# A change to a kernel

A Trainium2 kernel in Tile. Each change is traced through the code before it is run; then its result is given, and at the end why.

## The reference

~~~python
import numpy as np
import jax
import jax.numpy as jnp
def _softmax(x, axis=-1):
    return jax.nn.softmax(x, axis=axis)
def _gelu(x):
    return jax.nn.gelu(x, approximate=True)
def _silu(x):
    return jax.nn.silu(x)
def _sigmoid(x):
    return jax.nn.sigmoid(x)
def _layernorm(x, axis=-1, eps=1e-05):
    m = jnp.mean(x, axis=axis, keepdims=True)
    v = jnp.var(x, axis=axis, keepdims=True)
    return (x - m) / jnp.sqrt(v + eps)
def _scatter_add(tgt, idx, src, axis=0):
    return tgt.at[idx].add(src)
def _segment_sum(src, seg, n):
    return jax.ops.segment_sum(src, seg, n)
kernel_name = 'mk_cond_resid_d1_seqx_r4_8c6c49'
def setup_inputs(seed: int=0):
    np.random.seed(seed)
    _w = jnp.asarray
    def _rec_inputs():
        import jax
        import jax.numpy as jnp
        _rk = jax.random.key(seed)
        x = -0.0002928 + 1 * jax.random.normal(jax.random.fold_in(_rk, 1), (64, 64, 256), jnp.float32)
        _lenS = 64 - jax.random.randint(jax.random.fold_in(_rk, 7), (64,), 0, max(1, 64 // 4) + 1, jnp.int32)
        _lenS2 = 64 - jax.random.randint(jax.random.fold_in(_rk, 8), (64,), 0, max(1, 64 // 4) + 1, jnp.int32)
        cond_256 = -0.106481 + 1.03144 * jax.random.normal(jax.random.fold_in(_rk, 11), (64, 64), jnp.float32)
        return (x, cond_256)
    x, cond_256 = _rec_inputs()
    def _L0_cond_setup():
        import jax, jax.numpy as jnp
        import numpy as np
        TOP_K = 2
        EPS = 1e-06
        B, S, H, G, E, M = (2, 512, 256, 64, 8, 512)
        key = jax.random.key(seed)
        ks = jax.random.split(key, 16)
        s_h = 1.0 / np.sqrt(H)
        s_g = 1.0 / np.sqrt(G)
        s_m = 1.0 / np.sqrt(M)
        return {'x': jax.random.normal(ks[0], (B, S, H), jnp.float32), 'genre_embed': jax.random.normal(ks[1], (B, 1, G), jnp.float32), 'rms_w': jnp.ones((H,), jnp.float32), 'wg_W': jax.random.normal(ks[2], (H, E), jnp.float32) * s_h, 'wg_b': jnp.zeros((E,), jnp.float32), 'gg_W': jax.random.normal(ks[3], (G, E), jnp.float32) * s_g, 'gg_b': jnp.zeros((E,), jnp.float32), 'W1': jax.random.normal(ks[4], (E, H, M), jnp.float32) * s_h, 'b1': jnp.zeros((E, M), jnp.float32), 'W2': jax.random.normal(ks[5], (E, M, M), jnp.float32) * s_m, 'b2': jnp.zeros((E, M), jnp.float32), 'W3': jax.random.normal(ks[6], (E, M, H), jnp.float32) * s_m, 'b3': jnp.zeros((E, H), jnp.float32)}
    _L0_cond_all = _L0_cond_setup()
    _L0_cond_in = {k: v for k, v in _L0_cond_all.items() if k in ('rms_w', 'wg_W', 'wg_b', 'gg_W', 'gg_b', 'W1', 'b1', 'W2', 'b2', 'W3', 'b3')}
    del _L0_cond_all
    return {'x': x, 'cond_256': cond_256, 'L0_cond_rms_w': _L0_cond_in['rms_w'], 'L0_cond_wg_W': _L0_cond_in['wg_W'], 'L0_cond_wg_b': _L0_cond_in['wg_b'], 'L0_cond_gg_W': _L0_cond_in['gg_W'], 'L0_cond_gg_b': _L0_cond_in['gg_b'], 'L0_cond_W1': _L0_cond_in['W1'], 'L0_cond_b1': _L0_cond_in['b1'], 'L0_cond_W2': _L0_cond_in['W2'], 'L0_cond_b2': _L0_cond_in['b2'], 'L0_cond_W3': _L0_cond_in['W3'], 'L0_cond_b3': _L0_cond_in['b3']}
def reference(x, cond_256, L0_cond_rms_w, L0_cond_wg_W, L0_cond_wg_b, L0_cond_gg_W, L0_cond_gg_b, L0_cond_W1, L0_cond_b1, L0_cond_W2, L0_cond_b2, L0_cond_W3, L0_cond_b3):
    import jax
    import jax.numpy as jnp
    def _L0_cond_ref(x, genre_embed, rms_w, wg_W, wg_b, gg_W, gg_b, W1, b1, W2, b2, W3, b3):
        import jax, jax.numpy as jnp
        import numpy as np
        TOP_K = 2
        EPS = 1e-06
        E = W1.shape[0]
        var = jnp.mean(x * x, axis=-1, keepdims=True)
        xn = rms_w * (x * jax.lax.rsqrt(var + EPS))
        gate = xn @ wg_W + wg_b + (genre_embed @ gg_W + gg_b)
        gate_w = jax.nn.softmax(gate, axis=-1)
        topk_w, topk_i = jax.lax.top_k(gate_w, TOP_K)
        cw = jnp.sum(jax.nn.one_hot(topk_i, E, dtype=x.dtype) * topk_w[..., None], axis=-2)
        h1 = jax.nn.relu(jnp.einsum('bsh,ehm->bsem', x, W1) + b1)
        h2 = jax.nn.relu(jnp.einsum('bsem,emn->bsen', h1, W2) + b2)
        out_e = jnp.einsum('bsen,enh->bseh', h2, W3) + b3
        return jnp.einsum('bseh,bse->bsh', out_e, cw)
    x = x + _L0_cond_ref(x, cond_256[:, None, :], L0_cond_rms_w, L0_cond_wg_W, L0_cond_wg_b, L0_cond_gg_W, L0_cond_gg_b, L0_cond_W1, L0_cond_b1, L0_cond_W2, L0_cond_b2, L0_cond_W3, L0_cond_b3)
    return x
_drawn_inputs = setup_inputs
def setup_inputs(seed=0):
    import zlib
    import numpy as np
    out = dict(_drawn_inputs(seed))
    spreads = {'L0_cond_rms_w': (1.0, 0.2),
     'L0_cond_wg_b': (0.0, 0.1),
     'L0_cond_gg_b': (0.0, 0.1),
     'L0_cond_b1': (0.0, 0.32),
     'L0_cond_b2': (0.0, 0.1),
     'L0_cond_b3': (0.0, 0.1)}
    factors = {}
    for name, (base, spread) in spreads.items():
        noise = np.random.default_rng([zlib.crc32(name.encode()), seed]).standard_normal(out[name].shape)
        drawn = base * np.exp(spread * noise) if base else spread * noise
        out[name] = jnp.asarray(drawn.astype(out[name].dtype))
    for name, factor in factors.items():
        out[name] = (out[name] * factor).astype(out[name].dtype)
    return out
~~~

## The kernel

This version passes the check below.

~~~python
from contextlib import ExitStack
import concourse.bass as bass
import concourse.tile as tile
from concourse import mybir
from concourse.bass import ts
from concourse.masks import make_identity
from concourse._compat import with_exitstack
F32 = mybir.dt.float32
F16 = mybir.dt.float16
I32 = mybir.dt.int32
AF = mybir.ActivationFunctionType
ALU = mybir.AluOpType
AX = mybir.AxisListType
EPS = 1e-6
BIG = 3.0e38
@with_exitstack
def kernel_body(
    ctx: ExitStack,
    tc: tile.TileContext,
    x: bass.AP,
    cond: bass.AP,
    rms_w: bass.AP,
    wg_W: bass.AP,
    wg_b: bass.AP,
    gg_W: bass.AP,
    gg_b: bass.AP,
    W1: bass.AP,
    b1: bass.AP,
    W2: bass.AP,
    b2: bass.AP,
    W3: bass.AP,
    b3: bass.AP,
    out: bass.AP,
):
    nc = tc.nc
    V = nc.vector
    P = 128
    B, S, H = x.shape
    G = cond.shape[1]
    E, _, M = W1.shape
    NT = B * S
    NI = NT // P
    TPB = 4
    NG = NI // TPB
    HC = H // P
    MC = M // P
    REP = P // B
    TOPK = 2
    NA = 8
    GA = NA // TPB
    NB = NI - NA
    BT = 128
    NPAIR = NT * TOPK
    NREST = (NPAIR - TOPK * BT + E * (BT - 1)) // BT
    NSURE = (NPAIR - E * BT) // BT
    GC = 16
    NCH = TOPK * NI // GC
    xrows = x.rearrange("b s h -> (b s) h")
    orows = out.rearrange("b s h -> (b s) h")
    xr = xrows.rearrange("(p i) h -> p i h", p=P)
    our = orows.rearrange("(p i) h -> p i h", p=P)
    cwdA = tc.dram_tile([NT, E], F32, name="cwdA")
    cwdR = tc.dram_tile([NT, E], F32, name="cwdR")
    const = ctx.enter_context(tc.tile_pool(name="const", bufs=1))
    wall = ctx.enter_context(tc.tile_pool(name="wall", bufs=1))
    psum = ctx.enter_context(tc.tile_pool(name="psum", bufs=1, space=bass.MemoryType.PSUM))
    PB = [psum.tile([P, 512], F32, tag=f"pb{k}", name=f"pb{k}") for k in range(8)]
    def buf(pool, shape, name, dt=F32):
        return pool.tile(shape, dt, tag=name, name=name)
    rings = {}
    def ring(pool, shape, tag, bufs, b, dt=F32):
        if tag not in rings:
            rings[tag] = [buf(pool, shape, f"{tag}_{k}", dt) for k in range(bufs)]
        return rings[tag][b % bufs]
    rwT = const.tile([P, HC], F32, name="rwT")
    nc.scalar.dma_start(rwT, rms_w.rearrange("(c p) -> p c", p=P))
    wg_in = const.tile([P, HC, E], F32, name="wg_in")
    nc.scalar.dma_start(wg_in, wg_W.rearrange("(c p) e -> p c e", p=P))
    cond_sb = const.tile([B, G], F32, name="cond_sb")
    nc.scalar.dma_start(cond_sb, cond)
    gg_sb = const.tile([G + 2, E], F32, name="gg_sb")
    nc.scalar.dma_start(gg_sb[0:G, :], gg_W)
    nc.scalar.dma_start(gg_sb[G : G + 1, :], gg_b.unsqueeze(0))
    nc.scalar.dma_start(gg_sb[G + 1 : G + 2, :], wg_b.unsqueeze(0))
    vecs = const.tile([2 * E * MC, P], F32, name="vecs")
    b3_sb = const.tile([P, E, H], F32, name="b3_sb")
    w1a = wall.tile([P, E, HC, M], F32, name="w1a")
    w2a = wall.tile([P, E, MC, M], F32, name="w2a")
    w3a = wall.tile([P, E, MC, H], F32, name="w3a")
    big = wall.tile([P, NG - GA, TPB, H], F32, name="big")
    bigf = big.rearrange("p j k h -> p (j k h)")
    hid = wall.tile([P, 4, MC, BT], F32, name="hid")
    ident = const.tile([P, P], F32, name="ident")
    make_identity(nc, ident)
    ones = const.tile([P, P], F32, name="ones")
    nc.gpsimd.memset(ones, 1.0)
    rank = const.tile([P, E], F32, name="rank")
    nc.gpsimd.iota(rank, [[-1, E]], base=E, channel_multiplier=0, allow_small_or_imprecise_dtypes=True)
    tri = const.tile([P, P], F32, name="tri")
    nc.gpsimd.affine_select(
        out=tri, in_=ones, pattern=[[1, P]], compare_op=ALU.is_gt, fill=0.0, base=0, channel_multiplier=-1
    )
    seg = const.tile([P, E, NB], F32, name="seg")
    nc.gpsimd.memset(seg, 1.0)
    nc.gpsimd.memset(seg[:, :, 0:1], 0.0)
    segA = const.tile([P, E, NA], F32, name="segA")
    nc.gpsimd.memset(segA, 1.0)
    nc.gpsimd.memset(segA[:, :, 0:1], 0.0)
    iotx = const.tile([P, P, GC], F16, name="iotx")
    nc.gpsimd.iota(iotx, [[1, P], [0, GC]], base=0, channel_multiplier=0, allow_small_or_imprecise_dtypes=True)
    iot = const.tile([P, NREST], F32, name="iot")
    nc.gpsimd.iota(iot, [[1, NREST]], base=0, channel_multiplier=0, allow_small_or_imprecise_dtypes=True)
    OFFA = NT // 2 - 4
    assert OFFA % NI >= NA
    toka = const.tile([P, NA], F32, name="toka")
    nc.gpsimd.iota(toka, [[1, NA]], base=-OFFA, channel_multiplier=NI, allow_small_or_imprecise_dtypes=True)
    tokc = const.tile([P, NI], F32, name="tokc")
    nc.gpsimd.iota(tokc, [[1, NI]], base=-NT // 2, channel_multiplier=NI, allow_small_or_imprecise_dtypes=True)
    tokv = const.tile([P, NI], F32, name="tokv")
    tok16 = const.tile([P, NI], F16, name="tok16")
    idxA = const.tile([P, E], I32, name="idxA")
    idxR = const.tile([P, NREST], I32, name="idxR")
    ebt = const.tile([P, NREST], I32, name="ebt")
    nex = const.tile([P, 1], I32, name="nex")
    vT = const.tile([P, 2, E, MC], F32, name="vT")
    xin = [big[:, j % (NG - GA)] for j in range(NG)]
    def load_x(j):
        nc.sync.dma_start(xin[j], xr[:, ts(j, TPB), :])
    gx = ctx.enter_context(tc.tile_pool(name="gx", bufs=1))
    def t2(name, n, dt=F32):
        return buf(gx, [P, n], name, dt)
    def t3(name, n):
        return buf(gx, [P, n, E], name)
    def te(name, dt=F32):
        return buf(gx, [P, E], name, dt)
    cw8B = t3("cw8B", NI)
    warm, ggate = te("warm"), te("ggate")
    wg_sb = buf(gx, [P, HC, 32], "wg_sb")
    condT = buf(gx, [G + 2, B, REP], "condT")
    ss = t2("ss", NI)
    graw = t3("graw", NI)
    gTs = buf(gx, [P, TPB * P], "gTs")
    ohA = buf(gx, [P, P, GC], "hotA", F16)
    sqs = {"A": buf(gx, [P, H], "sqA", F16), "V": buf(gx, [P, H], "sqV", F16)}
    TB = [PB[k] for k in (0, 1, 2, 5)]
    def squares(i, eng):
        xi = xin[i // TPB][:, i % TPB, :]
        if eng == "A":
            nc.scalar.activation(sqs[eng], xi, AF.Square, accum_out=ss[:, i : i + 1])
        else:
            V.tensor_tensor_reduce(sqs[eng], xi, xi, 1.0, 0.0, ALU.mult, ALU.add, ss[:, i : i + 1])
    def turn(j, c, n, eng):
        tp, xTc = TB[n], hid[:, n].rearrange("p c t -> p (c t)")
        for k in range(TPB):
            nc.tensor.transpose(tp[:, ts(k, P)], xin[j][:, k, ts(c, P)], ident)
        if eng == "V":
            V.tensor_copy(xTc, tp)
        else:
            nc.scalar.copy(xTc, tp)
    def gates(c, bufs):
        for q, n in enumerate(bufs):
            nc.tensor.matmul(
                PB[3][32 * q : 32 * q + 32, :],
                lhsT=wg_sb[:, c, :],
                rhs=hid[:, n].rearrange("p c t -> p (c t)"),
                start=(c == 0),
                stop=(c == HC - 1),
            )
    def upright(nq):
        R = 32 * nq
        nc.scalar.copy(gTs[0:R, :], PB[3][0:R, :])
        gtp = PB[4][:, 0 : TPB * R].rearrange("p (k r) -> p k r", k=TPB)
        for k in range(TPB):
            nc.tensor.transpose(gtp[:, k], gTs[0:R, ts(k, P)], ident[0:R, 0:R])
        return gtp.rearrange("p k (q e) -> p q k e", q=nq)[:, :, :, 0:E]
    class Part:
        def __init__(self, z, i0, i1):
            self.i0, self.i1, self.n, self.z = i0, i1, i1 - i0, z
            n = self.n
            self.t = {a: t2(f"{a}{z}", n) for a in ("var", "root", "y", "t", "rstd", "m1", "m2", "top", "den", "d2")}
            self.gate, self.w = t3(f"gate{z}", n), t3(f"w{z}", n)
            self.oh, self.pr = (buf(gx, [P, TOPK, n, E], f"{a}{z}") for a in ("oh", "pr"))
            self.inc = buf(gx, [P, E, n], f"inc{z}")
            self.seg = segA if z == "A" else seg
            self.off = PB[6][:, 128 : 128 + 2 * E].rearrange("p (a e) -> p a e", a=2)
            self.cw8 = cw8B[:, i0:i1, :] if z == "B" else t3("cw8A", n)
        def over_e(self, t):
            return t.unsqueeze(2).to_broadcast([P, self.n, E])
        def over_i(self, t):
            return t.unsqueeze(1).to_broadcast([P, self.n, E])
        def norm(self):
            var, root, y, t, rstd = (self.t[a] for a in ("var", "root", "y", "t", "rstd"))
            V.tensor_scalar(var, ss[:, self.i0 : self.i1], 1.0 / H, EPS, ALU.mult, ALU.add)
            nc.scalar.activation(root, var, AF.Sqrt)
            V.reciprocal(y, root)
            V.tensor_tensor(t, var, y, ALU.mult)
            V.tensor_tensor(t, t, y, ALU.mult)
            V.tensor_scalar(t, t, -0.5, 1.5, ALU.mult, ALU.add)
            V.tensor_tensor(rstd, y, t, ALU.mult)
        def choose(self, raw):
            m1, m2, top = (self.t[a] for a in ("m1", "m2", "top"))
            gate, left, rstd = self.gate, self.pr[:, 0], self.t["rstd"]
            if raw is None:
                V.tensor_tensor(gate, graw[:, self.i0 : self.i1, :], self.over_e(rstd), ALU.mult)
            else:
                q = raw.shape[1]
                V.tensor_tensor(
                    gate.rearrange("p (q k) e -> p q k e", q=q),
                    raw,
                    self.over_e(rstd).rearrange("p (q k) e -> p q k e", q=q),
                    ALU.mult,
                )
            yield
            V.tensor_tensor(gate, gate, self.over_i(ggate), ALU.add)
            yield
            for k, (g, m) in enumerate(((gate, m1), (left, m2))):
                sc = self.oh[:, k]
                V.tensor_reduce(m, g, AX.X, ALU.max)
                yield
                if k == 0:
                    nc.gpsimd.tensor_tensor(self.w, gate, self.over_e(m1), ALU.subtract)
                V.tensor_tensor(sc, g, self.over_e(m), ALU.is_equal)
                yield
                V.tensor_tensor(sc, sc, self.over_i(rank), ALU.mult)
                yield
                V.tensor_reduce(top, sc, AX.X, ALU.max)
                yield
                V.tensor_tensor(sc, sc, self.over_e(top), ALU.is_equal)
                yield
                if k == 0:
                    V.scalar_tensor_tensor(left, sc, -BIG, gate, ALU.mult, ALU.add)
                    yield
        def count(self):
            mask = self.pr[:, 1].rearrange("p i e -> p (i e)").rearrange("p (e i) -> p e i", e=E)
            V.tensor_tensor(mask.rearrange("p e i -> p i e"), self.oh[:, 0], self.oh[:, 1], ALU.add)
            V.tensor_tensor_scan(
                self.inc.rearrange("p e i -> p (e i)"),
                self.seg.rearrange("p e i -> p (e i)"),
                mask.rearrange("p e i -> p (e i)"),
                0.0,
                ALU.mult,
                ALU.add,
            )
        def totals(self):
            cnt = self.inc[:, :, self.n - 1]
            nc.tensor.matmul(self.off[:, 0, :], lhsT=tri, rhs=cnt, start=True, stop=True)
            nc.tensor.matmul(self.off[:, 1, :], lhsT=ones, rhs=cnt, start=True, stop=True)
        def pick(self, dst, vals):
            V.tensor_tensor(self.pr, vals.unsqueeze(1).to_broadcast([P, TOPK, self.n, E]), self.oh, ALU.mult)
            with nc.allow_low_precision(reason="one term of the sum is not 0, and ranks are exact"):
                V.tensor_reduce(dst, self.pr, AX.X, ALU.add)
        def exps(self):
            d2 = self.t["d2"]
            nc.scalar.activation(self.w, self.w, AF.Exp)
            V.tensor_tensor(d2, self.t["m2"], self.t["m1"], ALU.subtract)
            nc.scalar.activation(d2, d2, AF.Exp)
        def weights(self):
            den, d2 = self.t["den"], self.t["d2"]
            V.tensor_reduce(den, self.w, AX.X, ALU.add)
            V.reciprocal(den, den)
            V.tensor_tensor(d2, d2, den, ALU.mult)
        def spread(self, cwd, cw8, i0):
            nc.gpsimd.tensor_tensor(self.cw8, self.oh[:, 0], self.over_e(self.t["den"]), ALU.mult)
            nc.gpsimd.tensor_tensor(self.w, self.oh[:, 1], self.over_e(self.t["d2"]), ALU.mult)
            nc.gpsimd.tensor_tensor(self.cw8, self.cw8, self.w, ALU.add)
            nc.gpsimd.dma_start(cwd.rearrange("(p i) e -> p i e", p=P)[:, i0 : i0 + cw8.shape[1], :], cw8)
    pA, pB = Part("A", 0, NA), Part("B", NA, NI)
    lo16A = t2("lo16A", GC, F16)
    mvA = buf(gx, [P, GC, E], "mvA", F16)
    totA = te("totA")
    sa, sb = t2("sa", NREST), t2("sb", NREST)
    def load_weights(e):
        nc.sync.dma_start(w1a[:, e], W1[e].rearrange("(c p) m -> p c m", p=P))
        nc.sync.dma_start(w2a[:, e], W2[e].rearrange("(c p) n -> p c n", p=P))
        nc.sync.dma_start(w3a[:, e], W3[e].rearrange("(c p) h -> p c h", p=P))
    fills = []
    def first_part():
        nc.scalar.activation(warm, ones[:, 0:E], AF.Sqrt)
        V.memset(wg_sb, 0.0)
        V.memset(condT[G : G + 2, :, :], 1.0)
        nc.gpsimd.memset(cw8B, 0.0)
        nc.gpsimd.dma_start(cwdA.rearrange("(p i) e -> p i e", p=P)[:, NA:NI, :], cw8B[:, NA:NI, :])
        for j in range(NG - GA):
            nc.sync.dma_start(xin[j], xr[:, ts(j, TPB), :])
        nc.sync.dma_start(vecs[0 : E * MC, :], b1.rearrange("e (c p) -> (e c) p", p=P))
        nc.sync.dma_start(vecs[E * MC : 2 * E * MC, :], b2.rearrange("e (c p) -> (e c) p", p=P))
        cps = PB[6][0:G, 0:B]
        nc.tensor.transpose(cps, cond_sb, ident[:B, :B])
        for c in range(HC):
            V.tensor_scalar(wg_sb[:, c, 0:E], wg_in[:, c, :], rwT[:, c : c + 1], None, ALU.mult)
        for q in range(REP):
            V.tensor_copy(condT[0:G, :, q], cps)
        turn(0, 0, 0, "V")
        turn(0, 1, 1, "A")
        gps = PB[6][:, 64 : 64 + E]
        nc.tensor.matmul(gps, lhsT=condT.rearrange("g b r -> g (b r)"), rhs=gg_sb, start=True, stop=True)
        for i in range(TPB):
            squares(i, "VVAA"[i])
        turn(1, 0, 2, "V")
        turn(1, 1, 3, "A")
        for i in range(TPB):
            squares(TPB + i, "VVAA"[i])
        V.tensor_copy(ggate, gps)
        gates(0, (0, 2))
        gates(1, (1, 3))
        pA.norm()
        raw = upright(GA)
        for j in range(NG - GA, NG):
            nc.sync.dma_start(xin[j], xr[:, ts(j, TPB), :])
        load_weights(0)
        load_weights(1)
        fills.append(nc.sync.dma_start(our[:, 0:NA, :], xr[:, 0:NA, :]))
        load_weights(2)
        nc.sync.dma_start(b3_sb, b3.unsqueeze(0).to_broadcast([P, E, H]))
        for e in range(3, E):
            load_weights(e)
        fills.append(nc.sync.dma_start(our[:, NA:NI, :], xr[:, NA:NI, :]))
        for q in range(4):
            turn(GA + q, 0, q, "A")
        gates(0, range(4))
        for _ in pA.choose(raw):
            pass
        pA.count()
        for q in range(2):
            turn(GA + q, 1, q, "A")
        pA.totals()
        slot = pA.gate
        V.scalar_tensor_tensor(
            slot, pA.inc.rearrange("p e i -> p i e"), -1.0, pA.over_i(pA.off[:, 0, :]), ALU.add, ALU.add
        )
        pA.pick(lo16A.rearrange("p (k i) -> p k i", k=TOPK), slot)
        V.tensor_tensor(ohA, iotx, lo16A.unsqueeze(1).to_broadcast([P, P, GC]), ALU.is_equal)
        V.tensor_tensor(
            mvA.rearrange("p (k i) e -> p k i e", k=TOPK),
            pA.oh,
            toka.unsqueeze(1).unsqueeze(3).to_broadcast([P, TOPK, NA, E]),
            ALU.mult,
        )
        V.tensor_copy(totA, pA.off[:, 1, :])
        for q in range(2, 4):
            turn(GA + q, 1, q, "A")
        gates(1, range(4))
        raw = upright(4)
        nc.scalar.copy(graw[:, NA : NA + 4 * TPB, :].rearrange("p (q k) e -> p q k e", q=4), raw)
        tabA = PB[7][:, 0:E]
        for g in range(GC):
            nc.tensor.matmul(tabA, lhsT=ohA[:, :, g], rhs=mvA[:, g, :], start=(g == 0), stop=(g == GC - 1))
        V.tensor_scalar(sa[:, 0:E], tabA, 0.0, float(NT), ALU.is_equal, ALU.mult)
        V.scalar_tensor_tensor(idxA, tabA, float(OFFA), sa[:, 0:E], ALU.add, ALU.add)
    def second_part():
        j0 = GA + 4
        for c in range(HC):
            for q in range(2):
                turn(j0 + q, c, 2 * c + q, "A")
        for c in range(HC):
            gates(c, (2 * c, 2 * c + 1))
        raw = upright(2)
        nc.scalar.copy(graw[:, j0 * TPB : NI, :].rearrange("p (q k) e -> p q k e", q=2), raw)
        vps = PB[6][:, 256 : 256 + 2 * E * MC]
        nc.tensor.transpose(vps, vecs, ident[: 2 * E * MC, : 2 * E * MC])
        pA.exps()
        V.tensor_copy(vT.rearrange("p l e c -> p (l e c)"), vps)
        pA.weights()
        pA.spread(cwdA, pA.cw8, 0)
    mms = []
    def table():
        for lo, hi, g in mms:
            nc.tensor.matmul(PB[7][:, 0:NREST], lhsT=lo, rhs=hi, start=(g == 0), stop=(g == TOPK * NI - 1))
        mms.clear()
    def rest():
        pB.norm()
        yield 1500
        for _ in pB.choose(None):
            yield 420
        pB.count()
        yield 1100
        yield None
        pB.totals()
        more, mm, nbf, endb, base, offs = (te(a) for a in ("more", "mm", "nbf", "endb", "base", "offs"))
        nb_i = te("nb_i", I32)
        V.tensor_scalar(more, totA, float(-BT), 0.0, ALU.add, ALU.max)
        V.tensor_tensor(mm, more, pB.off[:, 1, :], ALU.add)
        V.tensor_scalar(nb_i, mm, float(BT - 1), None, ALU.add)
        V.tensor_scalar(nb_i, nb_i, BT.bit_length() - 1, None, ALU.arith_shift_right)
        V.tensor_copy(nbf, nb_i)
        V.tensor_tensor_scan(endb, ones[:, 0:E], nbf, 0.0, ALU.mult, ALU.add)
        V.tensor_scalar(nex, endb[:, E - 1 : E], float(-NSURE), None, ALU.add)
        V.tensor_tensor(base, endb, nbf, ALU.subtract)
        V.tensor_scalar(base, base, float(BT), None, ALU.mult)
        V.tensor_tensor(offs, base, more, ALU.add)
        V.scalar_tensor_tensor(offs, pB.off[:, 0, :], -1.0, offs, ALU.add, ALU.add)
        yield 2200
        slot = pB.gate
        V.tensor_tensor(slot, pB.inc.rearrange("p e i -> p i e"), pB.over_i(offs), ALU.add)
        yield 500
        sl, rk, low = (buf(gx, [P, TOPK, m], a) for a, m in (("sl", NI), ("rk", NA), ("low", NA)))
        pB.pick(sl[:, :, NA:NI], slot)
        yield 1200
        pA.pick(sl[:, :, 0:NA], pA.over_i(base))
        V.tensor_copy(rk, lo16A.rearrange("p (k i) -> p k i", k=TOPK))
        V.scalar_tensor_tensor(sl[:, :, 0:NA], rk, float(-BT), sl[:, :, 0:NA], ALU.add, ALU.add)
        V.tensor_scalar(low, rk, float(BT), float(-4 * NPAIR), ALU.is_lt, ALU.mult)
        V.tensor_tensor(sl[:, :, 0:NA], sl[:, :, 0:NA], low, ALU.add)
        yield 1200
        slf = sl.rearrange("p k i -> p (k i)")
        N2 = TOPK * NI
        sli, sub = t2("sli", N2, I32), t2("sub", N2, I32)
        lo16, hi16 = t2("lo16", N2, F16), t2("hi16", N2, F16)
        V.tensor_copy(sli, slf)
        V.tensor_scalar(sub, sli, P - 1, None, ALU.bitwise_and)
        V.tensor_copy(lo16, sub)
        V.tensor_scalar(sli, sli, P.bit_length() - 1, None, ALU.arith_shift_right)
        V.tensor_copy(hi16, sli)
        yield 1000
        pB.exps()
        yield 200
        pB.weights()
        yield 800
        nc.gpsimd.tensor_copy(cw8B[:, 0:NA, :], pA.cw8)
        pB.spread(cwdR, cw8B, 0)
        ebf = t2("ebf", NREST)
        ebc = gTs[:, 0 : NREST * (E - 1)].rearrange("p (t e) -> p t e", e=E - 1)
        V.tensor_tensor(
            ebc,
            iot.unsqueeze(2).to_broadcast([P, NREST, E - 1]),
            endb[:, 0 : E - 1].unsqueeze(1).to_broadcast([P, NREST, E - 1]),
            ALU.is_ge,
        )
        yield 750
        V.tensor_reduce(ebf, ebc, AX.X, ALU.add)
        V.tensor_copy(ebt, ebf)
        yield 950
        tab = PB[7][:, 0:NREST]
        LW, HW = P * GC // 2, NREST * GC // 2
        for c in range(NCH):
            cols = slice(c * GC, (c + 1) * GC)
            b0 = (c % 2) * (LW + 2 * HW)
            ohl = bigf[:, b0 : b0 + LW].bitcast(F16).rearrange("p (r g) -> p r g", g=GC)
            ohh = bigf[:, b0 + LW : b0 + LW + HW].bitcast(F16).rearrange("p (t g) -> p t g", g=GC)
            ohv = bigf[:, b0 + LW + HW : b0 + LW + 2 * HW].bitcast(F16).rearrange("p (g t) -> p g t", g=GC)
            V.tensor_tensor(ohl, iotx, lo16[:, cols].unsqueeze(1).to_broadcast([P, P, GC]), ALU.is_equal)
            yield 1250
            V.tensor_tensor(
                ohh, iotx[:, 0:NREST, :], hi16[:, cols].unsqueeze(1).to_broadcast([P, NREST, GC]), ALU.is_equal
            )
            yield 750
            i0 = c * GC % NI
            V.tensor_tensor(
                ohv.rearrange("p g t -> p t g"),
                ohh,
                tok16[:, i0 : i0 + GC].unsqueeze(1).to_broadcast([P, NREST, GC]),
                ALU.mult,
            )
            for g in range(GC):
                mms.append((ohl[:, :, g], ohv[:, g, :], c * GC + g))
            yield 1300
        yield None
        V.tensor_scalar(sa, tab, 0.0, -1.0, ALU.is_gt, ALU.mult)
        V.scalar_tensor_tensor(sa, tab, float(NT // 2), sa, ALU.add, ALU.add)
        V.tensor_scalar(sb, tab, 0.0, float(NT), ALU.is_equal, ALU.mult)
        V.tensor_tensor(idxR, sa, sb, ALU.add)
        yield 800
    run = ctx.enter_context(tc.tile_pool(name="run", bufs=1))
    ww, xT, h1s, h2s, ex, cgs = {}, {}, {}, {}, {}, {}
    adds = []
    def index(b):
        return idxA[:, b : b + 1] if b < E else idxR[:, b - E : b - E + 1]
    def fetch(dst, src, b):
        nc.gpsimd.indirect_dma_start(
            out=dst,
            out_offset=None,
            in_=src,
            in_offset=bass.IndirectOffsetOnAxis(ap=index(b), axis=0),
            bounds_check=NT - 1,
            oob_is_err=False,
        )
    def gather(b):
        g = ring(run, [P, H], "xg", 3, b)
        fetch(g, xrows, b)
    def gather_cw(b):
        cg = cgs[b] = ring(run, [P, E], "cg", 3, b)
        fetch(cg, (cwdA if b < E else cwdR)[:, :], b)
    def transpose_x(b):
        g = rings["xg"][b % 3]
        tp = PB[4][:, 0 : HC * BT].rearrange("p (c t) -> p c t", c=HC)
        for c in range(HC):
            nc.tensor.transpose(tp[:, c, :], g[:, ts(c, P)], ident)
        xTb = ring(run, [P, HC, BT], "xTb", 2, b)
        V.tensor_copy(xTb, tp)
        xT[b] = xTb
    st1 = bigf[:, 0 : HC * M].rearrange("p (c m) -> p c m", c=HC)
    st3 = bigf[:, HC * M : HC * M + MC * H].rearrange("p (c h) -> p c h", c=MC)
    st2 = bigf[:, HC * M + MC * H :].rearrange("p (s c m) -> p s c m", s=2, c=MC)
    def stage_1(b):
        if b < E:
            ww[b] = [w1a[:, b], vT[:, :, b, :], w2a[:, b], w3a[:, b]]
            return
        loads, (e,) = nc.values_load_multi_w_load_instructions(
            ebt[0:1, b - E : b - E + 1],
            engines=[mybir.EngineType.DVE],
            min_val=0,
            max_val=E - 1,
            skip_runtime_bounds_check_because="a count of E - 1 comparisons",
        )
        for ld in loads:
            tc.keep_in_program_order(ld)
        e = ex[b] = bass.ds(e, 1)
        w1 = st1
        bb = ring(run, [P, 2, MC], "bb", 3, b)
        V.tensor_copy(w1, w1a[:, e].rearrange("p e c m -> p (e c) m"))
        V.tensor_copy(bb.unsqueeze(2), vT[:, :, e])
        ww[b] = [w1, bb, None, None]
    def stage_2(b):
        if b < E:
            return
        w2 = st2[:, b % 2]
        V.tensor_copy(w2, w2a[:, ex[b]].rearrange("p e c m -> p (e c) m"))
        ww[b][2] = w2
    def stage_3(b):
        cg = cgs.pop(b)
        bc = ring(run, [P, H], "bc", 2, b)
        if b < E:
            cw, b3e = cg[:, b : b + 1], b3_sb[:, b, :]
        else:
            e = ex.pop(b)
            w3 = st3
            V.tensor_copy(w3, w3a[:, e].rearrange("p e c m -> p (e c) m"))
            ww[b][3] = w3
            cw = ring(run, [P, 1], "cw", 3, b)
            V.tensor_copy(cw, cg[:, e])
            b3e = b3_sb[:, e].rearrange("p e h -> p (e h)")
        V.tensor_scalar(bc, b3e, cw, None, ALU.mult)
        ww[b] += [cw, bc]
    def layer1(b):
        w1, bb = ww[b][0:2]
        xTb = xT.pop(b)
        h1 = hid[:, b % 2]
        for m in range(MC):
            ph = PB[m][:, 0:BT]
            for c in range(HC):
                nc.tensor.matmul(
                    ph, lhsT=w1[:, c, ts(m, P)], rhs=xTb[:, c, :], start=(c == 0), stop=(c == HC - 1)
                )
            nc.scalar.activation(h1[:, m, :], ph, AF.Relu, bias=bb[:, 0, m : m + 1])
        h1s[b] = h1
    def layer2(b):
        _, bb, w2 = ww[b][0:3]
        h1 = h1s.pop(b)
        h2 = hid[:, 2 + b % 2]
        for n in range(MC):
            ph = PB[n][:, 0:BT]
            for m in range(MC):
                nc.tensor.matmul(
                    ph, lhsT=w2[:, m, ts(n, P)], rhs=h1[:, m, :], start=(m == 0), stop=(m == MC - 1)
                )
            nc.scalar.activation(h2[:, n, :], ph, AF.Relu, bias=bb[:, 1, n : n + 1])
        h2s[b] = h2
    def layer3(b):
        w3, cw, bc = ww.pop(b)[3:6]
        h2 = h2s.pop(b)
        y = ring(run, [P, H], "y", 2, b)
        po = PB[5][:, 0:H]
        for n in range(MC):
            nc.tensor.matmul(po, lhsT=h2[:, n, :], rhs=w3[:, n, :], start=(n == 0), stop=(n == MC - 1))
        V.scalar_tensor_tensor(y, po, cw, bc, ALU.mult, ALU.add)
        add = nc.gpsimd.indirect_dma_start(
            out=orows,
            out_offset=bass.IndirectOffsetOnAxis(ap=index(b), axis=0),
            in_=y,
            in_offset=None,
            bounds_check=NT - 1,
            oob_is_err=False,
            compute_op=ALU.add,
        )
        if b < E:
            tc.declare_no_dep(add.ins, fills[1].ins, reason="the first E tiles hold tokens of the first part alone")
        behind = [adds[-1]] if adds else [fills[0]]
        if b == E:
            behind.append(fills[1])
        for a in behind:
            tc.add_manual_dep(
                add.ins,
                a.ins.name,
                mybir.DependencyInfo(mybir.DependencyClass.Sync, mybir.DependencyReason.DATA),
                reason="a token's row is read and written back",
            )
        adds.append(add)
    def step(s, last, more=None):
        late = s + 2 == E
        if s + 2 < last and not late:
            gather(s + 2)
        if s < last:
            gather_cw(s)
            layer1(s)
        if s + 1 < last:
            transpose_x(s + 1)
            stage_1(s + 1)
        if s == last:
            layer3(s - 2)
            stage_3(s - 1)
        if 1 <= s <= last:
            layer2(s - 1)
        if more is not None:
            more()
        if s + 1 < last:
            stage_2(s + 1)
        if s >= 2 and s != last:
            layer3(s - 2)
        if 1 <= s < last:
            stage_3(s - 1)
        if late:
            gather(s + 2)
    SURE = E + NSURE
    CUT = SURE - 2
    for k in range(3):
        nc.gpsimd.memset(ring(run, [P, H], "xg", 3, k), 0.0)
        nc.gpsimd.memset(ring(run, [P, E], "cg", 3, k), 0.0)
    V.tensor_scalar(tokv, tokc, 0.0, None, ALU.is_ge)
    V.tensor_tensor(tokv, tokv, tokc, ALU.add)
    V.tensor_copy(tok16, tokv)
    with tc.manual_schedule():
        first_part()
        gather(0)
        gather(1)
        second_part()
        stage_1(0)
        transpose_x(0)
        for i in range(NA, NI):
            squares(i, "AV"[i % 2])
        other = rest()
        def routing(ns):
            while ns > 0:
                c = next(other, None)
                if c is None:
                    break
                ns -= c
        def finish():
            for c in other:
                if c is None:
                    table()
        routing(2000)
        for s in range(E - 1):
            table()
            step(s, SURE, more=lambda: routing(4600) if s < E - 2 else finish())
    ENGS = (mybir.EngineType.PE, mybir.EngineType.DVE, mybir.EngineType.Activation, mybir.EngineType.Pool)
    nextra = nc.values_load(
        nex[0:1, 0:1],
        min_val=0,
        max_val=NREST - NSURE,
        skip_runtime_bounds_check_because="the tiles behind the first E are NSURE to NREST",
    )
    for s in range(E - 1, CUT):
        if s == CUT - 1:
            tc.switch_hint({e: nextra for e in ENGS}, NREST - NSURE + 1, "tail")
        step(s, SURE)
    kept = (ww, xT, h1s, h2s, ex, cgs)
    state = [{k: list(v) if isinstance(v, list) else v for k, v in d.items()} for d in kept]
    done = list(adds)
    for k in tc.Switch(nextra, NREST - NSURE + 1, hint="tail"):
        for d, old in zip(kept, state):
            d.clear()
            d.update({b: list(v) if isinstance(v, list) else v for b, v in old.items()})
        adds[:] = done
        for s in range(CUT, SURE + k + 2):
            step(s, SURE + k)
_INS = [
    "x", "cond_256", "L0_cond_rms_w", "L0_cond_wg_W", "L0_cond_wg_b", "L0_cond_gg_W", "L0_cond_gg_b",
    "L0_cond_W1", "L0_cond_b1", "L0_cond_W2", "L0_cond_b2", "L0_cond_W3", "L0_cond_b3",
]
_OUTS = [((64, 64, 256), "float32")]
def kernel(**inputs):
    import numpy as _np
    import concourse.bacc as _bacc
    import concourse.tile as _tile
    from concourse import mybir as _mybir
    from concourse.bass_utils import run_bass_kernel_spmd as _run
    nc = _bacc.Bacc("TRN2", target_bir_lowering=False, num_devices=1)
    arrays, args = {}, []
    for name in _INS:
        a = _np.ascontiguousarray(inputs[name])
        arrays[f"in_{name}_dram"] = a
        args.append(nc.dram_tensor(f"in_{name}_dram", a.shape, _mybir.dt.from_np(a.dtype), kind="ExternalInput").ap())
    for i, (shape, dtype) in enumerate(_OUTS):
        dt = _mybir.dt.from_np(_np.dtype(dtype))
        args.append(nc.dram_tensor(f"out_{i}_dram", shape, dt, kind="ExternalOutput").ap())
    with _tile.TileContext(nc) as tc:
        kernel_body(tc, *args)
    r = _run(nc, [arrays], core_ids=[0])
    got = tuple(r.results[0][f"out_{i}_dram"] for i in range(len(_OUTS)))
    return got[0]
~~~

## The check

Each version is built for the chip and then run in the instruction-level simulator with its race detector on. The run must end, and the outputs must be finite and agree with the reference within bounds. A version can fail by a data race, a semaphore race, a deadlock, NaN or inf, wrong values, a read of memory that it has not written, or a refusal by the build. The simulator fills memory that was never written with NaN and refuses most reads of bytes that still belong to an earlier tile. Tile gives a tile its slot at its first write; tiles of one tag take their slots in the order in which the code first writes them, while other ready work may be reordered; a deadlock over slots is found when the kernel is built.

## Change 1, to the kernel above

~~~diff
--- before.py
+++ after.py
@@ -157,19 +157,19 @@
             V.tensor_copy(xTc, tp)
         else:
             nc.scalar.copy(xTc, tp)
-    def gates(c, bufs):
+    def gates(c, bufs, bank=PB[3]):
         for q, n in enumerate(bufs):
             nc.tensor.matmul(
-                PB[3][32 * q : 32 * q + 32, :],
+                bank[32 * q : 32 * q + 32, :],
                 lhsT=wg_sb[:, c, :],
                 rhs=hid[:, n].rearrange("p c t -> p (c t)"),
                 start=(c == 0),
                 stop=(c == HC - 1),
             )
-    def upright(nq):
+    def upright(nq, bank=PB[3], dst=PB[4]):
         R = 32 * nq
-        nc.scalar.copy(gTs[0:R, :], PB[3][0:R, :])
-        gtp = PB[4][:, 0 : TPB * R].rearrange("p (k r) -> p k r", k=TPB)
+        nc.scalar.copy(gTs[0:R, :], bank[0:R, :])
+        gtp = dst[:, 0 : TPB * R].rearrange("p (k r) -> p k r", k=TPB)
         for k in range(TPB):
             nc.tensor.transpose(gtp[:, k], gTs[0:R, ts(k, P)], ident[0:R, 0:R])
         return gtp.rearrange("p k (q e) -> p q k e", q=nq)[:, :, :, 0:E]
@@ -182,7 +182,7 @@
             self.oh, self.pr = (buf(gx, [P, TOPK, n, E], f"{a}{z}") for a in ("oh", "pr"))
             self.inc = buf(gx, [P, E, n], f"inc{z}")
             self.seg = segA if z == "A" else seg
-            self.off = PB[6][:, 128 : 128 + 2 * E].rearrange("p (a e) -> p a e", a=2)
+            self.off = PB[6][:, 448 : 448 + 2 * E].rearrange("p (a e) -> p a e", a=2)
             self.cw8 = cw8B[:, i0:i1, :] if z == "B" else t3("cw8A", n)
         def over_e(self, t):
             return t.unsqueeze(2).to_broadcast([P, self.n, E])
@@ -318,6 +318,8 @@
         for q in range(4):
             turn(GA + q, 0, q, "A")
         gates(0, range(4))
+        squares(NA, "A")
+        squares(NA + 1, "A")
         for _ in pA.choose(raw):
             pass
         pA.count()
@@ -339,9 +341,12 @@
         V.tensor_copy(totA, pA.off[:, 1, :])
         for q in range(2, 4):
             turn(GA + q, 1, q, "A")
+        squares(NA + 2, "A")
         gates(1, range(4))
         raw = upright(4)
         nc.scalar.copy(graw[:, NA : NA + 4 * TPB, :].rearrange("p (q k) e -> p q k e", q=4), raw)
+        squares(NA + 3, "A")
+        squares(NA + 4, "A")
         tabA = PB[7][:, 0:E]
         for g in range(GC):
             nc.tensor.matmul(tabA, lhsT=ohA[:, :, g], rhs=mvA[:, g, :], start=(g == 0), stop=(g == GC - 1))
@@ -349,19 +354,20 @@
         V.scalar_tensor_tensor(idxA, tabA, float(OFFA), sa[:, 0:E], ALU.add, ALU.add)
     def second_part():
         j0 = GA + 4
+        for i in range(NA + 8, NI - 4):
+            squares(i, "V")
         for c in range(HC):
             for q in range(2):
                 turn(j0 + q, c, 2 * c + q, "A")
         for c in range(HC):
-            gates(c, (2 * c, 2 * c + 1))
-        raw = upright(2)
+            gates(c, (2 * c, 2 * c + 1), PB[7])
+        raw = upright(2, PB[7], PB[6])
         nc.scalar.copy(graw[:, j0 * TPB : NI, :].rearrange("p (q k) e -> p q k e", q=2), raw)
-        vps = PB[6][:, 256 : 256 + 2 * E * MC]
+        vps = PB[6][:, 384 : 384 + 2 * E * MC]
         nc.tensor.transpose(vps, vecs, ident[: 2 * E * MC, : 2 * E * MC])
-        pA.exps()
         V.tensor_copy(vT.rearrange("p l e c -> p (l e c)"), vps)
-        pA.weights()
-        pA.spread(cwdA, pA.cw8, 0)
+        for i in range(NA + 5, NA + 8):
+            squares(i, "A")
     mms = []
     def table():
         for lo, hi, g in mms:
@@ -369,7 +375,11 @@
         mms.clear()
     def rest():
         pB.norm()
+        pA.exps()
         yield 1500
+        pA.weights()
+        pA.spread(cwdA, pA.cw8, 0)
+        yield 600
         for _ in pB.choose(None):
             yield 420
         pB.count()
@@ -590,7 +600,6 @@
         if s + 2 < last and not late:
             gather(s + 2)
         if s < last:
-            gather_cw(s)
             layer1(s)
         if s + 1 < last:
             transpose_x(s + 1)
@@ -610,6 +619,8 @@
             stage_3(s - 1)
         if late:
             gather(s + 2)
+        if s < last:
+            gather_cw(s)
     SURE = E + NSURE
     CUT = SURE - 2
     for k in range(3):
@@ -625,8 +636,8 @@
         second_part()
         stage_1(0)
         transpose_x(0)
-        for i in range(NA, NI):
-            squares(i, "AV"[i % 2])
+        for i in range(NI - 4, NI):
+            squares(i, "V")
         other = rest()
         def routing(ns):
             while ns > 0:
@@ -638,18 +649,21 @@
             for c in other:
                 if c is None:
                     table()
-        routing(2000)
+        routing(1)
         for s in range(E - 1):
             table()
             step(s, SURE, more=lambda: routing(4600) if s < E - 2 else finish())
     ENGS = (mybir.EngineType.PE, mybir.EngineType.DVE, mybir.EngineType.Activation, mybir.EngineType.Pool)
-    nextra = nc.values_load(
-        nex[0:1, 0:1],
-        min_val=0,
-        max_val=NREST - NSURE,
-        skip_runtime_bounds_check_because="the tiles behind the first E are NSURE to NREST",
-    )
     for s in range(E - 1, CUT):
+        if s == CUT - 2:
+            loads, (nextra,) = nc.values_load_multi_w_load_instructions(
+                nex[0:1, 0:1],
+                min_val=0,
+                max_val=NREST - NSURE,
+                skip_runtime_bounds_check_because="the tiles behind the first E are NSURE to NREST",
+            )
+            for ld in loads:
+                tc.keep_in_program_order(ld)
         if s == CUT - 1:
             tc.switch_hint({e: nextra for e in ENGS}, NREST - NSURE + 1, "tail")
         step(s, SURE)
~~~

### Trace

1. Hunks in order.
- `gates` and `upright` gain bank parameters, with PB[3] and PB[4] as defaults.
- `self.off` moves to PB[6] columns 448:464.
- `squares` for i = 8..12 are spread through first_part.
- second_part takes `squares` 16..27 on V and 13..15 on A. Its gates go to PB[7], its upright result to PB[6], and `vps` to PB[6] 384:448. `pA.exps`, `weights` and `spread` leave it.
- `rest()` gains exps after `pB.norm()`, then weights and spread with a new `yield 600`.
- `gather_cw(s)` moves from the head of `step` to its end.
- The trailing squares loop shrinks to 28..31 on V, and `routing(2000)` becomes `routing(1)`.
- `nextra` is loaded at s == CUT - 2 through the multi-load call.

2. Sizes. NT = 4096, NI = 32, NG = 8, GA = 2, NA = 8, NB = 24, E = 8, MC = 4, HC = 2. NPAIR = 8192; NREST = 8952 // 128 = 69; NSURE = 7168 // 128 = 56; SURE = 64; CUT = 62; NCH = 64 // 16 = 4.

3. Does every column of `ss` that `pB.norm()` reads get written? It reads 8:32. Writers: 8, 9, 10, 11, 12 in first_part; 16..27 and 13..15 in second_part; 28..31 before `rest()`. That is 24 distinct columns, all written earlier in the code. Their data: i = 24..27 is xin[6] (big slot 0) and i = 28..31 is xin[7] (slot 1). Both reloads are issued in first_part, before `load_weights(0)`, after the squares and transposes of x tiles 0 and 1. No column reads an absent tile. The scratch sqA is written only by ACT and sqV only by V.

4. PB[6] occupants. cps takes 0:64 on 64 partitions, gps 64:72, upright(2) TPB * 64 = 256 columns (0:256), vps 64 columns (384:448), off 448:464. The new upright overlaps cps and gps, but the `V.tensor_copy` into condT and into ggate consumed those in first_part. The old off at 128 would have been overlapped; the new one is not. A transpose with the first flag clears written-bits over the bank, which the Trainium skill's PSUM page says leaves data intact. Every off and gps matmul carries start and stop together, so no open sum in PB[6] can be broken.

5. Can engines meet in bank 6? ACT copies raw out of PB[6], then PE transposes vps into it, then V reads vps. PB[6] is one tile, and Tile serialises pairs of engines on one bank within a tensor, so the three are chained. `totA` and `slot` are V reads of off, earlier in the code than the PE writes; the same tracking orders them.

6. PB[7]. tabA accumulates 16 matmuls in columns 0:8, ending with stop, and V reads it into sa and idxA. Then gates write partitions 0:64, all 512 columns. q = 0 and q = 1 sit in different 32-partition quadrants, so each start at c = 0 leaves the other's sum alone; c = 1 adds. ACT copies rows 0:64 to gTs, and the transposes read gTs[0:64] with a 64 by 64 identity. Later table() opens its own group with start at g == 0 over 128 partitions. While that group stays open, layer1 and layer2 use banks 0..3, transpose_x bank 4 and layer3 bank 5: bank 7 has no other writer.

7. Is cwdA complete before its first gather? `routing(1)` runs norm and exps, gets 1500 and stops. Step 0 calls `more()`, whose first segment is `pA.weights()` and `pA.spread(cwdA, ...)`. Only afterwards comes the moved `gather_cw(0)`. The read of `cwdA[:, :]` thus follows both writes in program order, and cwdA is a Tile DRAM tile, so the wait is generated. At the old place, before layer1, the gather would have preceded the write.

8. Is `cgs[b]` present when popped? stage_3(s-1) runs in step s, and step s-1 ended with gather_cw(s-1). Trip s = 1 pops 0; s = 30 pops 29; s = last pops last-1, whose step had s < last. Ring slots: gathering s uses s % 3 while s-1 was just consumed. At s = CUT the saved state holds cgs[61]. Nothing is missing.

9. Does the changed pacing break the double-buffered one-hots? `finish()` calls table() only at None, so no more than two whole chunks may be pending. Yields by hand:
- Step 0: 600, then 10 of 13 choose yields of 420 (budget ends at -200).
- Step 1: 3 x 420, 1100, None, break.
- Step 2: 2200, 500, 1200, 1200 (-500).
- Step 3: 1000, 200, 800, 750, 950, 1250 (chunk 0's ohl).
- Step 4: 750, 1300, 1250, 750, 1300: chunks 0 and 1 queued in mms, different buffers.
- Step 5: table() emits 0 and 1 first; then chunk 2 entirely, then chunk 3's ohl and ohh.
- Step 6: table() emits chunk 2; finish forms chunk 3's ohv, None emits it, then idxR.
Chunk 2 overwrites buffer 0 only after chunk 0's matmuls are emitted, and chunk 3 likewise after chunk 1's. Flags run g = 0..63 in order. Then `late` at s = 6 gathers tile 8 with idxR ready; cwdR was spread in step 3 and is first gathered in step 8.

10. Are the moved pA values intact? exps reads pA.w, m1 and m2. pA.w was written by Pool in choose; pA.gate is reused as slot, but w is separate. pA.cw8 is formed in step 0 and copied to cw8B in step 3. `sl` picks use pA.oh, which spread only reads. Operands are SBUF on Pool, legal.

11. Big's reuse: ohl begins in step 3, after the last square (28..31) in the code, so WAR edges exist. st1 is first written in step 7's stage_1(8), after finish.

12. nextra: the range 7..61 includes s = 60, where it is bound, before `switch_hint` at 61 and `tc.Switch`. nex was written in rest() during step 2. stage_1 uses the same call and unpacking, there with an explicit engine list; here the list is omitted, and the callee's default is not printed. No shown line makes it narrower than `values_load`'s. The kept program order points backwards only, so it adds no visible cycle.

13. Weighing. No certain or possible fault was established. The riskiest new access is the gather from cwdA, closed by `gather_cw(s)` standing after `more()`; next is the one-hot pacing, closed by the step 9 count. Residual doubt lies with the unseen default of the load call. The forecast is that the version will pass.

Verdict before the run: it passes the check (chance of passing: 88 in 100).

### Result

The version passed the check.

## Why change 1 passed

A near version produced NaN or inf:

~~~text
NonfiniteError: cwdA_57 has 1024 nan elements, 100% of the runs that the gather moves
~~~

From that version to this one:

~~~diff
--- before.py
+++ after.py
@@ -378,9 +378,9 @@
         pA.exps()
         yield 1500
-        for _ in pB.choose(None):
-            yield 420
         pA.weights()
         pA.spread(cwdA, pA.cw8, 0)
         yield 600
+        for _ in pB.choose(None):
+            yield 420
         pB.count()
         yield 1100
~~~

The moved `gather_cw(s)` could most easily have broken the version. `pA.spread(cwdA, pA.cw8, 0)` now runs inside `rest()`, so the write of cwdA must be emitted before step 0 reaches `gather_cw(0)`. `routing(1)` stops at `yield 1500`. Step 0's `more()` then resumes with `pA.weights()` and the spread, ahead of `yield 600`, and the gather stands after `more()`. Program order is write, then read, and Tile adds the wait.

The near version put `pB.choose(None)` ahead of `pA.weights()` and the spread. Its 13 yields of 420 make 5460, above the 4600 of `routing(4600)`. Step 0 stops after 11 of them (4620), with the spread not emitted, and `gather_cw(0)` reads first. First-part tokens use columns 0 to NA of cwdA. The early `cw8B[:, NA:NI, :]` store never fills those, so they are NaN: 128 rows of 8 are the 1024 elements, 100%, of the message. The message does not name the gather, but by the count it is step 0's: step 1's `more()` emits the spread before `gather_cw(1)`.

The deciding rule is in the code: emission order under the routing budget, with a read made to wait only for the writes emitted before it. The checker's NaN fill exposes a breach.

On a chip. No chip run of this version is shown, and a pass in the simulator leaves that open.

The trace in hindsight. The forecast was right. Step 7 decided it: the spread is the first segment of step 0's `more()`, and the gather follows. The near version's NaN confirms that this order is the one that matters. Step 9's budget recounts correctly: 600 plus 10 of 13 choose yields, then 3 x 420 and 1100, with at most two chunks pending before `table()`. No step's conclusion is false, but step 8's "just consumed" is loose: for b < E, `cw` is a view of `cg` that `layer3(b)` still reads in step b + 2, and the slot is safe because it is gathered into again only in step b + 3. Step 12 rested on the unprinted default engine list of `values_load_multi_w_load_instructions`; the pass settles that doubt for the build and the simulator.

To carry over. When a DRAM write moves into a generator paced by a time budget, sum the yields before it and check that it is emitted before the first gather from that tensor.
